# A change to a kernel

A Trainium2 kernel in raw Bass. Each change is traced through the code before it is run; then its result is given, and at the end why.

## The inputs

From the reference program:

~~~python
kernel_name = 'mk_metaformer_d1_conv_nchw128_r2_5d9802'
~~~

The reference program's inputs, by name, type and shape:

~~~text
x: float32 [4, 64, 32, 32]
L0_conv_wq: float32 [64, 64]
L0_conv_wk: float32 [64, 64]
L0_conv_wv: float32 [64, 64]
L0_conv_rel_x: float32 [4, 7]
L0_conv_rel_y: float32 [4, 7]
L0_ffn_ffn_w1: float32 [33, 19, 64, 256]
L0_ffn_ffn_b1: float32 [33, 19, 256]
L0_ffn_ffn_w2: float32 [33, 19, 256, 64]
L0_ffn_ffn_b2: float32 [33, 19, 64]
L0_ffn_wq: float32 [33, 19, 64, 64]
L0_ffn_wk: float32 [33, 19, 64, 64]
L0_ffn_wv: float32 [33, 19, 64, 64]
L0_ffn_wo: float32 [33, 19, 64, 64]
L0_ffn_attn_mask: bool [33, 19]
L0_ffn_ffn_mask: bool [33, 19]
~~~

## The kernel

This version passes the check below. Parts that the changes do not touch are left out, as marked.

~~~python
from contextlib import ExitStack
import concourse.bass as bass
from concourse import mybir
F32 = mybir.dt.float32
F32R = mybir.dt.float32r
I32 = mybir.dt.int32
U32 = mybir.dt.uint32
U8 = mybir.dt.uint8
ALU = mybir.AluOpType
ACT = mybir.ActivationFunctionType
X = mybir.AxisListType.X
P = 128
C = 64
HH, WW = 32, 32
NPOS = HH * WW
COLS = 2 * NPOS
KS, PAD = 7, 3
HP, WP = HH + 2 * PAD, WW + 2 * PAD
BR, BC = 8, 16
KR, KC = BR + KS - 1, BC + KS - 1
NKEY = KR * KC
NCH, CH = 3, 103
NPAIR = 16
XROW, YROW = 64, 96
TX, TY = 32 + KC - 1, 32 + KR - 1
NB, NOPS, HID = 33, 19, 256
NTILE = 16
NT = 2 * NTILE
# ... lines 29 to 37 stand in the diff
        def sb(name, shape, dt=F32):
            return ctx.enter_context(nc.sbuf_tensor(name, shape, dt))
        def sem(name):
            return ctx.enter_context(nc.semaphore(name))
        ps = ctx.enter_context(nc.psum_tensor("ps", [P, 8, 512], F32))
        eye = sb("eye", [P, P])
# ... lines 44 to 55 left out
        osum = tabs[:, 0:COLS]
# ... lines 57 to 60 left out
        xc = sb("xc", [P, COLS])
        sq = sb("sq", [P, COLS])
        h2 = sb("h2", [P, COLS])
        arena = sb("arena", [P, 2 * 2 * NKC * 512])
# ... lines 65 to 68 left out
        prt = arena.rearrange("p (a b c q) -> p a b c q", a=2, b=2, c=NKC)
# ... lines 70 to 81 left out
        ahead_i = sb("ahead_i", [NOPS, NB + 1], I32)
        table = sb("table", [1, NOPS * (NB + 1)], I32)
# ... lines 84 to 89 stand in the diff
        g_st = sb("g_st", [P, 2, 2, NPOS], F32R)
        h_f, g_f = h_st.bitcast(F32), g_st.bitcast(F32)
# ... lines 92 to 119 stand in the diff
                eng.alloc_register(f"{name}_{k}")
                for k in "op entry step cur last stride am fm n_att n_ffn event".split())
            for reg in (n_att, n_ffn, event, cur):
                eng.reg_mov(reg, 0)
            def sections():
                return eng.snap(n_att, min_val=0, max_val=NB) + eng.snap(n_ffn, min_val=0, max_val=NB)
            def load_next():
                eng.wait_ge(S["table_loaded"], 16)
                eng.wait_ge(S["decided"], sections() + 1)
                eng.sem_inc(S["passed"], 1)
                eng.load(op, idx8[0:1, 0:1])
                at = (eng.snap(op, min_val=0, max_val=NOPS - 1) * (NB + 1)
                      + eng.snap(cur, min_val=0, max_val=NB))
                eng.load(entry, table[0:1, bass.ds(at, 1)])
                eng.sem_inc(S["info_read"], 1)
# ... lines 135 to 152 left out
            def run(attention, feed_forward):
                eng.reg_mov(last, step)
                with eng.Fori(step, NB, stride):
                    run_event(attention, feed_forward)
                    eng.reg_alu(stride, step, last, op=ALU.subtract)
                    eng.reg_mov(last, step)
# ... lines 159 to 181 left out
            def attention(a, f, ev, row):
                sp.wait_ge(S["fold_d"], a + 1)
                sp.dma_start(wa[:], attn_pack[bass.ds(row, 1)].rearrange("o c k d -> (o c) k d")
                             ).then_inc(S["aw_loaded"], 16)
            def feed_forward(a, f, ev, row):
                sp.wait_ge(S["ffn_done"], f + 1)
                for h in range(2):
                    sp.dma_start(w1d[C * h:C * h + C, :],
                                 ffn_w1[bass.ds(row, 1)].rearrange("o c k -> (o c) k")
                                 ).then_inc(S["fw_loaded"], 16)
                sp.dma_start(w2p[:], ffn_pack[bass.ds(row, 1)].rearrange("o p k -> (o p) k")
                             ).then_inc(S["fw_loaded"], 16)
# ... lines 194 to 199 left out
                sp.sem_inc(S["passed"], 1)
# ... lines 201 to 205 left out
        def _(pool):
# ... lines 207 to 216 left out
            def stage(b2, hb, xb, p, early=False):
# ... lines 218 to 224 left out
                for h in range(2):
                    src = q_aug[:, bass.ds(2 * h + b2, 1), bass.ds(BR * hb, BR), BC * xb:BC * xb + BC]
                    ins = nc.gpsimd.tensor_tensor(
                        q_st[:, xb, h, :].rearrange("p (a r c) -> p a r c", a=1, c=BC), src,
                        ones_c[:].unsqueeze(2).unsqueeze(3).broadcast_to([P, 1, BR, BC]), ALU.mult)
                ins.then_inc(S["q_staged"], 1)
                if not early:
                    pool.wait_ge(S["v_turned"], p - 1)
                src = v_pad[:, bass.ds(b2, 1), bass.ds(BR * hb, KR), BC * xb:BC * xb + KC]
# ... lines 234 to 243 left out
            with pool.Fori(2, 8) as r:
                b2 = pool.snap(r // 4)
                hb = pool.snap(r % 4)
                for xb in range(2):
                    stage(b2, hb, xb, 2 * r + xb)
            def add_up(j):
# ... lines 250 to 271 stand in the diff
                nc.tensor.matmul(ps[:, j, :], centre_w[:], x2f[:, j * 512:j * 512 + 512],
                                 start=True, stop=True).then_inc(S["centred"], 1)
# ... lines 274 to 280 stand in the diff
                mm.then_inc(S["var_ready"], 1)
            def spread(k, j):
                pe.wait_ge(S["inv_ready"], 4 * k + j + 1)
                for odd in range(2):
                    for r in range(2):
                        mm = nc.tensor.matmul(ps[:, 4 + 2 * (j % 2) + r, P * odd:P * odd + P],
                                              spread_w[C * r:C * r + C, odd, :],
                                              sq[C * r:C * r + C, j * 512:j * 512 + P], start=True, stop=True)
                mm.then_inc(S["spread_ready"], 1)
# ... lines 290 to 293 left out
            for h in range(2):
                mm = nc.tensor.matmul(ps[C * h:C * h + C, 7, 0:TX + TY], wq_nat[:], rel_tab[:],
                                      start=True, stop=True)
            mm.then_inc(S["tab_ready"], 1)
# ... lines 298 to 415 left out
            def turn_row(bank, src=h2):
                nc.tensor.transpose(ps[0:1, bank, 0:P], src[:, 0:1], eye[:]).then_inc(S["row_turned"], 1)
# ... lines 418 to 423 left out
            pe.wait_ge(S["decided"], 1)
# ... lines 425 to 434 left out
            load_next, run, sections = routing(pe)
            load_next()
            variance(1, 3)
# ... lines 438 to 462 stand in the diff
                    mm.then_inc(S["vo_ready"], 1)
                def tile_scores(n):
# ... lines 465 to 472 stand in the diff
                        for part in range(2):
                            mm = nc.tensor.matmul(ps[:, 2 * h + c, :], g_st[:, b2, h, q0:q0 + P],
                                                  h_st[:, b2, h, part, c * 512:c * 512 + 512],
                                                  start=(part == 0), stop=(part == 1))
                    mm.then_inc(S["s_ready"], 1)
                def tile_turn(n):
                    pe.wait_ge(S["s_prob"], base + n + 1)
                    if n == 0:
                        pe.wait_ge(S["vo_copied"], 3 * a + 1)
                    else:
                        pe.wait_ge(S["s_pt"], base + n)
                    for c in range(NKC):
# ... lines 485 to 581 stand in the diff
        @block.scalar
        def _(act):
            def load_table(func):
                nc.scalar.activation(spare[:, 0:1], eps_c[:, 0:1], func)
            def square(k, j):
                act.wait_ge(S["centred"], 4 * k + j + 1)
                nc.scalar.activation(sq[:, j * 512:j * 512 + 512], ps[:, j, :],
                                     ACT.Square).then_inc(S["squared"], 1)
                nc.scalar.copy(xc[:, j * 512:j * 512 + 512], ps[:, j, :]).then_inc(S["centre_copied"], 1)
            def root(k, j):
                act.wait_ge(S["var_ready"], 4 * k + j + 1)
                nc.scalar.activation(sq[:, j * 512:j * 512 + P], ps[:, 4 + 2 * (j % 2), 0:P], ACT.Sqrt,
                                     bias=eps_c[:, k:k + 1]).then_inc(S["std_ready"], 1)
            act.dma_start(wq_nat[:], w_q).then_inc(S["t_loaded"], 16)
            act.dma_start(rel_tab[:], bias_tables).then_inc(S["t_loaded"], 16)
            act.dma_start(eye[:], ident).then_inc(S["eye_loaded"], 16)
# ... lines 598 to 647 left out
            def copy_turned(pp, p, early=False):
# ... lines 649 to 651 left out
                for h in range(2):
                    ins = nc.scalar.copy(prob_t[0:CH, pp, h, :, :],
                                         ps[0:CH, 4 + h, 0:NCH * P].rearrange("p (c q) -> p c q", c=NCH))
                ins.then_inc(S["pt_copied"], 1)
# ... lines 656 to 671 left out
            root(1, 1)
            square(1, 3)
# ... lines 674 to 699 stand in the diff
                                   ps[C * h:C * h + C, GBANK[2 * b2 + c], :]
                                   ).then_inc(S["g_high"], 1)
                def copy_values(i, b2, c0, bank, banks):
                    act.wait_ge(S["vo_ready"], 3 * a + i + 1)
                    nc.scalar.copy(vk[:, b2, c0:c0 + 4 * banks, :],
                                   ps[:, bank:bank + banks, :].rearrange("p b (c d) -> p (b c) d", c=4)
                                   ).then_inc(S["vo_copied"], 1)
                def exps(n):
                    act.wait_ge(S["s_negmax"], base + n + 1)
                    if n >= 2:
                        act.wait_ge(S["s_turned"], base + n - 1)
                    nc.scalar.activation(pr[:, n % 2, :], ps[:, 2 * (n % 2):2 * (n % 2) + 2, :],
# ... lines 712 to 742 stand in the diff
                    act.wait_ge(S["s_turned"], base + n + 1)
                    if n % 8 == 0 and n >= 16:
                        act.wait_ge(S["s_pv"], 4 * a + n // 8 - 1)
                    q0 = (n // 2 % 4) * P
                    nc.scalar.copy(prt[:, n // 8 % 2, n % 2, :, q0:q0 + P],
                                   ps[:, 4:6, :].rearrange("p b (c q) -> p (b c) q", c=4)
                                   ).then_inc(S["s_pt"], 1)
# ... lines 750 to 783 stand in the diff
            nc.vector.memset(idle_in[:], 0.0).then_inc(S["idle_set"], 1)
            nc.vector.memset(eps_c[:, 0:1], LN_C_EPS)
            nc.vector.memset(eps_c[:, 1:2], LN_T_EPS).then_inc(S["eps_set"], 1)
            dve.sem_inc(S["fold_d"], 1)
            dve.sem_inc(S["ffn_done"], 1)
            dve.wait_ge(S["mean_loaded"], 16)
            dve.wait_ge(S["eye_loaded"], 16)
            nc.vector.tensor_tensor(centre_w[:], eye[:], mean_w[:, 0:P], ALU.subtract).then_inc(S["centre_ready"], 1)
            def make_table():
                steps = [0]
                def step(ins):
                    steps[0] += 1
                    ins.then_inc(S["dve_step"], 1)
# ... lines 797 to 806 left out
                by, at = 1, 0
                while by < NB:
                    step(nc.vector.tensor_tensor(ahead[:, 1 - at, 0:NB], ahead[:, at, 0:NB],
                                                 ahead[:, at, by:by + NB], ALU.min))
                    by, at = 2 * by, 1 - at
                nc.vector.tensor_copy(ahead_i[:], ahead[:, at, 0:NB + 1]).then_inc(S["table_ready"], 1)
            def inverse(k, j):
# ... lines 814 to 826 stand in the diff
            scale(0, 1)
            inverse(0, 2)
            inverse(0, 3)
# ... lines 830 to 835 stand in the diff
                for h in range(2):
                    at = C * by_row + 32 * h
                    if not by_row:
                        dst = q_aug[XROW:XROW + 32, 2 * h:2 * h + 2, :, 8 * k:8 * k + 8].rearrange(
                            "p a r w -> p w a r")
                    else:
                        dst = q_aug[YROW:YROW + 32, 2 * h:2 * h + 2, 8 * k:8 * k + 8, :].rearrange(
                            "p a r w -> p r a w")
                    nc.vector.tensor_tensor(
                        dst, ps[at:at + 32, BBANK[k], :].rearrange("p (w a r) -> p w a r", w=8, a=2),
                        masks_xy[at:at + 32, 8 * k:8 * k + 8].unsqueeze(2).unsqueeze(3)
                        .broadcast_to([32, 8, 2, HH]), ALU.add).then_inc(S["bias_added"], 1)
            for k, by_row in ((0, 0), (0, 1), (1, 0), (2, 0), (3, 0)):
                add_bias(k, by_row)
            def maxima(pp, p):
                dve.wait_ge(S["scores_ready"], p + 1)
                nc.vector.tensor_reduce(negmax[:, pp, :], ps[:, 2 * pp:2 * pp + 2, 0:NKEY], X, ALU.max,
                                        negate=True).then_inc(S["negmax_ready"], 1)
            def normalise(pp, p):
                dve.wait_ge(S["exp_done"], p + 1)
                nc.vector.reciprocal(rinv[:, pp, :], rowsum[:, pp, :]).then_inc(S["rinv_ready"], 1)
                dve.wait_ge(S["rinv_ready"], p + 1)
                for h in range(2):
                    ins = nc.vector.tensor_scalar(prob[:, pp, h, 0:NKEY], prob[:, pp, h, 0:NKEY],
                                                  rinv[:, pp, h:h + 1], None, ALU.mult)
                ins.then_inc(S["probs_ready"], 1)
            def copy_values(pp, p, early=False):
                dve.wait_ge(S["v_turned"], p + 1)
                if not early:
                    dve.wait_ge(S["pv_done"], p - 1)
                nc.vector.tensor_copy(v_key[0:CH, pp, :, :],
                                      ps[0:CH, 6, 0:NCH * P].rearrange("p (c d) -> p c d", c=NCH)
                                      ).then_inc(S["vk_copied"], 1)
# ... lines 869 to 889 left out
            with dve.Fori(1, 7) as r:
                b2 = dve.snap(r // 4)
                hb = dve.snap(r % 4)
                for xb in range(2):
# ... lines 894 to 896 left out
                    copy_values(1 - xb, p + 1)
                    add_mixed(b2, hb, xb, p)
            def decide(n, bank, ev=None):
                dve.wait_ge(S["row_turned"], n + 1)
                if ev is not None:
                    dve.wait_ge(S["info_read"], readers * ev + readers)
                dve.sem_inc(S["passed"], 1)
                nc.vector.max(top8[:], ps[0:1, bank, 0:NOPS]).then_inc(S["op_max"], 1)
# ... lines 905 to 922 stand in the diff
            decide(0, 1)
# ... lines 924 to 946 stand in the diff
                    nc.vector.tensor_tensor(g_st[C * (1 - h):C * (1 - h) + C, b2, h, s],
                                            ps[C * h:C * h + C, GBANK[2 * b2 + c], :],
                                            g_f[C * h:C * h + C, b2, h, s], ALU.subtract
                                            ).then_inc(S["g_low"], 1)
                def maxima(n):
                    dve.wait_ge(S["s_ready"], base + n + 1)
                    nc.vector.tensor_reduce(negmax[:, 0, n % 2:n % 2 + 1],
                                            ps[:, 2 * (n % 2):2 * (n % 2) + 2, :],
                                            mybir.AxisListType.XY, ALU.max, negate=True
                                            ).then_inc(S["s_negmax"], 1)
                def normalise(n):
                    dve.wait_ge(S["s_exp"], base + n + 1)
                    nc.vector.reciprocal(rinv[:, 0, n % 2:n % 2 + 1], rowsum[:, 0, n % 2:n % 2 + 1]
                                         ).then_inc(S["s_rinv"], 1)
                    dve.wait_ge(S["s_rinv"], base + n + 1)
# ... lines 962 to 1041 stand in the diff
    key_onehot = np.zeros((C, HP, WP), np.float32)
    for r in range(KC):
# ... lines 1044 to 1057 left out
    for h in range(2):
        rows = slice(C * h, C * h + C)
        mean_mat[rows, rows] = 1.0 / C
        for slot in range(2):
            at = P + 32 * slot + 16 * slot + 8 * h
# ... lines 1063 to 1080 left out
        table, rel, period, length, at = ((0, rel_x, KC, TX, 0) if d < half else (1, rel_y, KR, TY, TX))
# ... lines 1082 to 1091 left out
    b2 = np.concatenate([flat(L0_ffn_ffn_b2)] * 2, axis=1)[:, :, None]
# ... lines 1093 to 1115 left out
~~~

## The check

Each version is built for the chip and then run in the instruction-level simulator with its race detector on. The run must end, and the outputs must be finite and agree with the reference within bounds. A version can fail by a data race, a semaphore race, a deadlock, NaN or inf, wrong values, a read of memory that it has not written, or a refusal by the build. The simulator fills memory that was never written with NaN and refuses most reads of bytes that still belong to an earlier tile.

## Change 1, to the kernel above

~~~diff
--- before.py
+++ after.py
@@ -29,9 +29,10 @@
 NKC = NPOS // P
 SCALE = float(C) ** -0.5
 LN_C_EPS, LN_T_EPS = 1e-6, 1e-5
-GBANK = (2, 6, 7, 6)
+GBANK = (2, 6, 6, 6)
 BBANK = (4, 5, 6, 7)
 W2COLS = 2 * C + 2 + 1
+TWICE = ((0, 0), (1, 0), (0, 1), (1, 1))
 def build(nc, x, w_qk, w_q, w_v, bias_tables, key_onehot, masks, ident, mean_mat, spread_mat, iotas,
           attn_mask, ffn_mask, attn_pack, ffn_w1, ffn_pack, out):
     with ExitStack() as ctx:
@@ -84,6 +85,7 @@
         top8 = sb("top8", [1, 8])
         idx8 = sb("idx8", [1, 8], U32)
         wa = sb("wa", [C, 4, C])
+        twice_w = sb("twice_w", [P, P])
         qk_bd = sb("qk_bd", [P, P])
         vo_bd = sb("vo_bd", [P, P])
         h_st = sb("h_st", [P, 2, 2, 2, NPOS], F32R)
@@ -92,28 +94,25 @@
         vk = sb("vk", [P, 2, NKC, P])
         pr = sb("pr", [P, 2, NPOS])
         w1d = sb("w1d", [P, HID])
-        w1_hi = sb("w1_hi", [P, HID], F32R)
-        w1_st = sb("w1_st", [P, HID], F32R)
         w2p = sb("w2p", [P, W2COLS])
-        hid = xc.rearrange("p (a b) -> p a b", a=4)
-        hid2 = sq.rearrange("p (a b) -> p a b", a=4)
+        hid = [arena[:, t * COLS:t * COLS + COLS].rearrange("p (a b) -> p a b", a=4) for t in range(2)]
         next_steps = nc.dram_tensor("next_steps", (NOPS, NB + 1), I32, kind="Internal").ap()
         names = """x0_loaded x1_loaded eye_loaded w_loaded c_loaded m_loaded t_loaded tabs_zeroed mean_loaded s_loaded zeroed w_zeroed eps_set
             idle_set centre_ready centred centre_copied squared var_ready std_ready normed tab_ready tab_copied qk_ready q_copied
             k_copied v_ready v_copied bias_ready bias_added q_staged v_staged scores_ready
             negmax_ready exp_done rinv_ready probs_ready probs_turned pt_copied v_turned
             vk_copied pv_done mixed spread_ready row_turned dve_step op_max decided passed
-            info_read section_done ffn_done table_ready table_spilled table_loaded
+            info_read ffn_done table_ready table_spilled table_loaded
             inv_ready aw_loaded fw_loaded fold_ready fold_a fold_d g_ready g_high g_low
             vo_ready vo_copied s_ready s_negmax s_exp s_rinv s_prob s_turned s_pt s_pv
-            a_stored w1_act w1_dve high_low_act high_low_dve hid_ready relu_act relu_dve
-            hid_down z_ready summed stored""".split()
+            h_ready twice_set twice_ready twice_high twice_low key_high key_twin key_low key_low_twin
+            hid_ready relu_act relu_dve hid_down summed stored""".split()
         S = {n: sem(n) for n in names}
         x_parts = [[x[2 * h + b2] for h in range(2)] for b2 in range(2)]
         o_parts = [[out[2 * h + b2].rearrange("c r w -> c (r w)") for h in range(2)] for b2 in range(2)]
         x2f = x2.rearrange("p a h w -> p (a h w)")
         block = ctx.enter_context(nc.Block())
-        readers = 5
+        readers = 4
         def routing(eng):
             name = eng.engine.name
             op, entry, step, cur, last, stride, am, fm, n_att, n_ffn, event = (
@@ -250,22 +249,9 @@
                 s = slice(j * 512, j * 512 + 512)
                 nc.gpsimd.tensor_tensor(osum[:, s], x2f[:, s], h2[:, s], ALU.add
                                         ).then_inc(S["summed"], 1)
-            load_next, run, sections = routing(pool)
-            load_next()
+            pool.wait_ge(S["h_ready"], 4)
             for j in range(4):
-                pool.wait_ge(S["normed"], 4 + j + 1)
                 add_up(j)
-            def attention(a, f, ev, row):
-                for j in range(4):
-                    pool.wait_ge(S["a_stored"], 4 * a + j + 1)
-                    pool.sem_inc(S["passed"], 1)
-                    add_up(j)
-            def feed_forward(a, f, ev, row):
-                for j in range(4):
-                    pool.wait_ge(S["z_ready"], 4 * f + j + 1)
-                    pool.sem_inc(S["passed"], 1)
-                    add_up(j)
-            run(attention, feed_forward)
         @block.tensor
         def _(pe):
             def centre(j):
@@ -274,7 +260,7 @@
             def variance(k, j):
                 pe.wait_ge(S["squared"], 4 * k + j + 1)
                 if j >= 2:
-                    pe.wait_ge(S["normed"], 4 * k + j - 1)
+                    pe.wait_ge(S["h_ready" if k else "normed"], j - 1)
                 for s in range(4):
                     mm = nc.tensor.matmul(ps[32 * s:32 * s + 32, 4 + 2 * (j % 2), 0:P], mean_w[:, P:P + 32],
                                           sq[:, j * 512 + P * s:j * 512 + P * s + P], start=True, stop=True)
@@ -438,25 +424,31 @@
             spread(1, 2)
             spread(1, 3)
             def attention(a, f, ev, row):
-                pe.wait_ge(S["normed"], 8)
+                base = pe.snap(NT * a)
+                chunks = pe.snap(4 * pe.snap(a + f))
                 pe.wait_ge(S["aw_loaded"], 16 * (a + 1))
+                pe.wait_ge(S["h_ready"], chunks + 3)
                 pe.sem_inc(S["passed"], 1)
                 for h in range(2):
-                    nc.tensor.matmul(ps[C * h:C * h + C, 0, 0:C], wa[:, 0, :], wa[:, 1, :],
+                    nc.tensor.matmul(ps[C * h:C * h + C, 2, 0:C], wa[:, 0, :], wa[:, 1, :],
                                      start=True, stop=True)
-                    mm = nc.tensor.matmul(ps[C * h:C * h + C, 1, 0:C], wa[:, 2, :], wa[:, 3, :],
+                    mm = nc.tensor.matmul(ps[C * h:C * h + C, 3, 0:C], wa[:, 2, :], wa[:, 3, :],
                                           start=True, stop=True)
                 mm.then_inc(S["fold_ready"], 1)
-                base = pe.snap(NT * a)
-                parts = pe.snap(16 * pe.snap(a + f))
+                def twice(c, bank):
+                    for h in range(2):
+                        mm = nc.tensor.matmul(ps[:, bank + h, :], twice_w[C * h:C * h + C, :],
+                                              h2[C * h:C * h + C, c * 512:c * 512 + 512],
+                                              start=True, stop=True)
+                    mm.then_inc(S["twice_ready"], 1)
                 def queries(b2, c):
-                    if (b2, c) == (1, 1):
-                        pe.wait_ge(S["g_low"], 8 * a + 4)
+                    if b2 == 1:
+                        pe.wait_ge(S["g_low"], 8 * a + 4 + 2 * c)
                     s0 = b2 * NPOS + c * 512
                     nc.tensor.matmul(ps[:, GBANK[2 * b2 + c], :], qk_bd[:], h2[:, s0:s0 + 512],
                                      start=True, stop=True).then_inc(S["g_ready"], 1)
-                def values(b2, chunks, bank):
-                    for i, c in enumerate(chunks):
+                def values(b2, cs, bank):
+                    for i, c in enumerate(cs):
                         s0 = b2 * NPOS + c * P
                         mm = nc.tensor.matmul(ps[:, bank + i // 4, (i % 4) * P:(i % 4) * P + P],
                                               h2[:, s0:s0 + P], vo_bd[:], start=True, stop=True)
@@ -465,8 +457,13 @@
                     b2, q0, h = n // NTILE, (n % NTILE) // 2 * P, n % 2
                     if n % 8 < 2:
                         pe.wait_ge(S["g_low"], 8 * a + 2 * (n // 8) + h + 1)
-                    if n % NTILE < 2:
-                        pe.wait_ge(S["high_low_act"], parts + 4 * (2 * b2 + 1) + 3 + h)
+                    if n < 2:
+                        pe.wait_ge(S["twice_low"], 4 * a + 3 + h)
+                    elif n % NTILE < 2:
+                        pe.wait_ge(S["key_high"], 4 * a + 3 + h)
+                        pe.wait_ge(S["key_twin"], 4 * a + 3 + h)
+                        pe.wait_ge(S["key_low"], 4 * a + 3 + h)
+                        pe.wait_ge(S["key_low_twin"], 4 * a + 3 + h)
                     if n >= 2:
                         pe.wait_ge(S["s_exp"], base + n - 1)
                     for c in range(2):
@@ -485,97 +482,93 @@
                         mm = nc.tensor.transpose(ps[:, 4 + c // 4, (c % 4) * P:(c % 4) * P + P],
                                                  pr[:, n % 2, c * P:c * P + P], eye[:])
                     mm.then_inc(S["s_turned"], 1)
-                def mix_chunk(k, c):
-                    g, cols = k // 2, slice(k % 2 * 256, k % 2 * 256 + 256)
-                    if c == 0:
-                        pe.wait_ge(S["s_pt"], base + 4 * k + 4)
-                        if k == 0:
-                            pe.wait_ge(S["g_low"], 8 * a + 6)
-                        if k == 2:
-                            pe.wait_ge(S["vo_copied"], 3 * a + 3)
-                        if k == 4:
-                            pe.wait_ge(S["decided"], a + f + 2)
-                        if k >= 4 and k % 2 == 0:
-                            pe.wait_ge(S["a_stored"], 4 * a + g - 1)
-                    for h in range(2):
-                        mm = nc.tensor.matmul(ps[C * h:C * h + C, 7 - g % 2, cols],
-                                              vk[:, k // 4, c, C * h:C * h + C],
-                                              prt[:, g % 2, h, c, cols],
-                                              start=(c == 0), stop=(c == NKC - 1))
-                    if k % 2 == 1 and c == NKC - 1:
+                def mix(j):
+                    g, cols = j // 4, slice(j % 4 * P, j % 4 * P + P)
+                    pe.wait_ge(S["s_pt"], base + 2 * j + 2)
+                    if j == 8:
+                        pe.wait_ge(S["vo_copied"], 3 * a + 3)
+                    if j % 4 == 0 and j > 0:
+                        pe.wait_ge(S["h_ready"], chunks + 4 + g)
+                    for c in range(NKC):
+                        for h in range(2):
+                            mm = nc.tensor.matmul(ps[C * h:C * h + C, 7, cols],
+                                                  vk[:, g // 2, c, C * h:C * h + C],
+                                                  prt[:, g % 2, h, c, cols],
+                                                  start=(c == 0), stop=(c == NKC - 1))
+                    if j % 4 == 3:
                         mm.then_inc(S["s_pv"], 1)
+                pe.wait_ge(S["h_ready"], chunks + 4)
+                twice(0, 4)
                 pe.wait_ge(S["fold_a"], a + 1)
-                pe.wait_ge(S["high_low_dve"], parts + 8)
                 queries(0, 0)
-                pe.wait_ge(S["fold_d"], a + 2)
-                pe.wait_ge(S["section_done"], a + f + 1)
-                values(0, range(NKC), 4)
+                twice(1, 6)
                 tile_scores(0)
                 tile_scores(1)
+                pe.wait_ge(S["fold_d"], a + 2)
+                values(0, range(NKC), 4)
                 for n in range(NT):
                     if n + 2 < NT:
                         tile_scores(n + 2)
-                    if n >= 4 and n % 4 > 0:
-                        mix_chunk(n // 4 - 1, n % 4 * 2)
+                    if n == NT - 1:
+                        mix(14)
                     tile_turn(n)
-                    if n == 0:
+                    if 3 <= n < NT - 1 and n % 2 == 1:
+                        mix((n - 3) // 2)
+                    if n == 1:
                         queries(0, 1)
-                    if n == 1:
+                    if n == 4:
                         queries(1, 0)
-                    if n == 3:
+                    if n == 6:
                         queries(1, 1)
-                    if n == 6:
+                    if n == 8:
                         pe.wait_ge(S["g_low"], 8 * a + 8)
                         values(1, range(4), 6)
-                    if n == 8:
+                    if n == 10:
                         pe.wait_ge(S["vo_copied"], 3 * a + 2)
                         values(1, range(4, NKC), 6)
-                    if n >= 4 and n % 4 == 0:
-                        mix_chunk(n // 4 - 1, 0)
-                    if n >= 4:
-                        mix_chunk(n // 4 - 1, n % 4 * 2 + 1)
                     if n == 14:
-                        pe.wait_ge(S["a_stored"], 4 * a + 1)
-                        turn_row(7)
-                for c in range(NKC):
-                    mix_chunk(NT // 4 - 1, c)
+                        pe.wait_ge(S["vo_copied"], 3 * a + 3)
+                        pe.wait_ge(S["h_ready"], chunks + 5)
+                        turn_row(6)
+                mix(15)
             def feed_forward(a, f, ev, row):
-                pe.wait_ge(S["normed"], 8)
-                pe.wait_ge(S["w1_act"], f + 1)
-                pe.wait_ge(S["w1_dve"], 2 * f + 2)
-                parts = pe.snap(16 * pe.snap(a + f))
-                def up(t):
-                    b2, s0 = t // 2, t % 2 * 512
+                chunks = pe.snap(4 * pe.snap(a + f))
+                pe.wait_ge(S["fw_loaded"], 48 * (f + 1))
+                def up(t, c):
+                    set0 = 4 * (t % 2)
+                    pe.wait_ge(S["h_ready"], chunks + t + 1)
                     for h in range(2):
-                        pe.wait_ge(S["high_low_act"], parts + 4 * t + 3 + h)
-                        if t > 0:
-                            pe.wait_ge(S["relu_act"], 8 * f + 2 * t - 1 + h)
-                            pe.wait_ge(S["relu_dve"], 8 * f + 2 * t - 1 + h)
-                        for c in range(2):
-                            for part in range(2):
-                                mm = nc.tensor.matmul(ps[:, 2 * h + c, :], w1_st[:, c * P:c * P + P],
-                                                      h_st[:, b2, h, part, s0:s0 + 512],
-                                                      start=(part == 0), stop=(part == 1))
-                        mm.then_inc(S["hid_ready"], 1)
+                        mm = nc.tensor.matmul(ps[:, set0 + 2 * h + c, :],
+                                              w1d[C * h:C * h + C, c * P:c * P + P],
+                                              h2[C * h:C * h + C, t * 512:t * 512 + 512],
+                                              start=True, stop=True)
+                    mm.then_inc(S["hid_ready"], 1)
                 def down(t):
-                    pe.wait_ge(S["relu_act"], 8 * f + 2 * t + 2)
-                    pe.wait_ge(S["relu_dve"], 8 * f + 2 * t + 2)
-                    src = hid if t % 2 == 0 else hid2
-                    for c in range(2):
+                    set0, first = 4 * (t % 2), t // 2
+                    for i in range(2):
+                        c = i ^ first
+                        pe.wait_ge(S["relu_act"], 8 * f + 2 * t + i + 1)
+                        pe.wait_ge(S["relu_dve"], 8 * f + 2 * t + i + 1)
                         for h in range(2):
-                            mm = nc.tensor.matmul(ps[C * h:C * h + C, 4 + t % 3, :],
-                                                  w2p[:, c * C:c * C + C], src[:, 2 * h + c, :],
-                                                  start=(c == 0), stop=(c == 1))
+                            mm = nc.tensor.matmul(ps[C * h:C * h + C, set0 + first, :],
+                                                  w2p[:, c * C:c * C + C], hid[t % 2][:, 2 * h + c, :],
+                                                  start=(i == 0), stop=(i == 1))
                     mm.then_inc(S["hid_down"], 1)
-                up(0)
-                up(1)
-                pe.wait_ge(S["section_done"], a + f + 1)
+                up(0, 0)
+                up(0, 1)
+                pe.wait_ge(S["h_ready"], chunks + 4)
+                up(1, 0)
+                up(1, 1)
                 down(0)
-                up(2)
+                up(2, 1)
+                pe.wait_ge(S["h_ready"], chunks + 5)
+                up(2, 0)
                 down(1)
-                pe.wait_ge(S["z_ready"], 4 * f + 1)
-                turn_row(7)
-                up(3)
+                turn_row(6)
+                up(3, 1)
+                pe.wait_ge(S["h_ready"], chunks + 6)
+                pe.wait_ge(S["decided"], a + f + 2)
+                up(3, 0)
                 down(2)
                 down(3)
             run(attention, feed_forward)
@@ -674,26 +667,14 @@
             root(1, 2)
             root(1, 3)
             load_table(ACT.Exp)
-            def high(t, h):
-                rows = slice(C * h, C * h + C)
-                nc.scalar.copy(h_st[rows, t // 2, h, 0, t % 2 * 512:t % 2 * 512 + 512],
-                               h2[rows, t * 512:t * 512 + 512]).then_inc(S["high_low_act"], 1)
-            def low(parts, t, h):
-                act.wait_ge(S["high_low_dve"], parts + 4 * t + 2 + 2 * h)
-                s = slice(t % 2 * 512, t % 2 * 512 + 512)
-                nc.scalar.copy(h_st[C * (1 - h):C * (1 - h) + C, t // 2, h, 1, s],
-                               h_f[C * h:C * h + C, t // 2, h, 1, s]).then_inc(S["high_low_act"], 1)
             load_next, run, sections = routing(act)
             load_next()
-            for t in range(2):
-                act.wait_ge(S["normed"], 4 + t + 1)
-                high(t, 0)
-                high(t, 1)
-                low(0, t, 0)
-                low(0, t, 1)
             def attention(a, f, ev, row):
                 base = act.snap(NT * a)
-                parts = act.snap(16 * act.snap(a + f))
+                def twice_high(c, h, bank):
+                    act.wait_ge(S["twice_ready"], 2 * a + c + 1)
+                    nc.scalar.copy(h_st[:, 0, h, 0, c * 512:c * 512 + 512], ps[:, bank + h, :]
+                                   ).then_inc(S["twice_high"], 1)
                 def query_high(b2, c, h):
                     act.wait_ge(S["g_ready"], 4 * a + 2 * b2 + c + 1)
                     nc.scalar.copy(g_st[C * h:C * h + C, b2, h, c * 512:c * 512 + 512],
@@ -712,31 +693,38 @@
                                          ACT.Exp, bias=negmax[:, 0, n % 2:n % 2 + 1],
                                          accum_out=rowsum[:, 0, n % 2:n % 2 + 1]
                                          ).then_inc(S["s_exp"], 1)
+                def key_high(c, h):
+                    rows, s0 = slice(C * h, C * h + C), c * 512
+                    nc.scalar.copy(h_st[rows, 1, h, 0, s0:s0 + 512], h2[rows, NPOS + s0:NPOS + s0 + 512]
+                                   ).then_inc(S["key_high"], 1)
+                def key_low_twin(c, h):
+                    s = slice(c * 512, c * 512 + 512)
+                    act.wait_ge(S["key_low"], 4 * a + 2 * c + h + 1)
+                    nc.scalar.copy(h_st[C * (1 - h):C * (1 - h) + C, 1, h, 1, s],
+                                   h_f[C * h:C * h + C, 1, h, 1, s]).then_inc(S["key_low_twin"], 1)
                 act.wait_ge(S["fold_ready"], a + 1)
                 for h in range(2):
                     ins = nc.scalar.mul(qk_bd[C * h:C * h + C, C * h:C * h + C],
-                                        ps[C * h:C * h + C, 0, 0:C], SCALE)
+                                        ps[C * h:C * h + C, 2, 0:C], SCALE)
                 ins.then_inc(S["fold_a"], 1)
+                twice_high(0, 0, 4)
                 query_high(0, 0, 0)
+                twice_high(1, 0, 6)
+                twice_high(0, 1, 4)
                 query_high(0, 0, 1)
+                twice_high(1, 1, 6)
                 exps(0)
                 copy_values(0, 0, 0, 4, 2)
-                def next_high(t, h):
-                    act.wait_ge(S["a_stored"], 4 * a + t + 1)
-                    high(t, h)
-                between = {1: lambda: (query_high(0, 1, 0), query_high(0, 1, 1)),
-                           2: lambda: (query_high(1, 0, 0), query_high(1, 0, 1)),
-                           3: lambda: high(2, 0),
-                           4: lambda: (query_high(1, 1, 0), query_high(1, 1, 1)),
-                           5: lambda: high(2, 1), 7: lambda: copy_values(1, 1, 0, 6, 1),
-                           8: lambda: low(parts, 2, 0),
-                           9: lambda: (copy_values(2, 1, 4, 6, 1), low(parts, 2, 1)),
-                           10: lambda: (high(3, 0), high(3, 1)),
-                           12: lambda: low(parts, 3, 0), 13: lambda: low(parts, 3, 1),
-                           16: lambda: next_high(0, 0), 17: lambda: next_high(0, 1),
-                           18: lambda: low(parts + 16, 0, 0), 19: lambda: low(parts + 16, 0, 1),
-                           23: lambda: next_high(1, 0), 24: lambda: next_high(1, 1),
-                           25: lambda: low(parts + 16, 1, 0), 26: lambda: low(parts + 16, 1, 1)}
+                between = {0: lambda: (key_high(0, 0), key_high(0, 1)),
+                           2: lambda: (query_high(0, 1, 0), query_high(0, 1, 1)),
+                           3: lambda: key_high(1, 0),
+                           4: lambda: (query_high(1, 0, 0), query_high(1, 0, 1)),
+                           6: lambda: (query_high(1, 1, 0), query_high(1, 1, 1)),
+                           7: lambda: key_high(1, 1),
+                           8: lambda: copy_values(1, 1, 0, 6, 1),
+                           10: lambda: (copy_values(2, 1, 4, 6, 1), key_low_twin(0, 0)),
+                           11: lambda: key_low_twin(0, 1),
+                           12: lambda: key_low_twin(1, 0), 13: lambda: key_low_twin(1, 1)}
                 for n in range(NT):
                     if n + 1 < NT:
                         exps(n + 1)
@@ -750,34 +738,26 @@
                     if n in between:
                         between[n]()
             def feed_forward(a, f, ev, row):
-                act.wait_ge(S["normed"], 8)
                 act.wait_ge(S["fw_loaded"], 48 * (f + 1))
-                nc.scalar.copy(w1_st[0:C, :], w1d[0:C, :]).then_inc(S["w1_act"], 1)
-                parts = act.snap(16 * act.snap(a + f))
-                def relu(t, h):
-                    dst = hid if t % 2 == 0 else hid2
-                    act.wait_ge(S["hid_ready"], 8 * f + 2 * t + h + 1)
+                def relu(t, i):
+                    c = i ^ (t // 2)
+                    act.wait_ge(S["hid_ready"], 8 * f + 2 * t + i + 1)
                     if t >= 2:
                         act.wait_ge(S["hid_down"], 4 * f + t - 1)
-                    nc.scalar.activation(dst[:, 2 * h, :], ps[:, 2 * h, :], ACT.Relu,
-                                         bias=w2p[:, 2 * C:2 * C + 1]).then_inc(S["relu_act"], 1)
-                for t in range(2):
+                    nc.scalar.activation(hid[t % 2][:, c, :], ps[:, 4 * (t % 2) + c, :], ACT.Relu,
+                                         bias=w2p[:, 2 * C + c:2 * C + c + 1]).then_inc(S["relu_act"], 1)
+                def store(t):
+                    act.wait_ge(S["hid_down"], 4 * f + t + 1)
+                    act.wait_ge(S["summed"], 4)
+                    nc.scalar.activation(h2[:, t * 512:t * 512 + 512], ps[:, 4 * (t % 2) + t // 2, :],
+                                         ACT.Identity, bias=w2p[:, 2 * C + 2:2 * C + 3]
+                                         ).then_inc(S["h_ready"], 1)
+                for t in range(4):
                     relu(t, 0)
-                    if t == 0:
-                        act.wait_ge(S["section_done"], a + f + 1)
-                    high(t + 2, 0)
-                    high(t + 2, 1)
-                    low(parts, t + 2, 0)
                     relu(t, 1)
-                    low(parts, t + 2, 1)
-                for t in range(2):
-                    relu(t + 2, 0)
-                    relu(t + 2, 1)
-                    act.wait_ge(S["z_ready"], 4 * f + t + 1)
-                    high(t, 0)
-                    high(t, 1)
-                    low(parts + 16, t, 0)
-                    low(parts + 16, t, 1)
+                    if t > 0:
+                        store(t - 1)
+                store(3)
             run(attention, feed_forward)
         @block.vector
         def _(dve):
@@ -814,13 +794,13 @@
                 rstd = sq[:, j * 512:j * 512 + P]
                 dve.wait_ge(S["std_ready"], 4 * k + j + 1)
                 nc.vector.reciprocal(rstd, rstd).then_inc(S["inv_ready"], 1)
-            def scale(k, j):
+            def scale(k, j, done="normed"):
                 at, bank = j * 512, 4 + 2 * (j % 2)
                 dve.wait_ge(S["centre_copied"], 4 * k + j + 1)
                 dve.wait_ge(S["spread_ready"], 4 * k + j + 1)
                 nc.vector.tensor_tensor(h2[:, at:at + 512].rearrange("p (b q) -> p b q", b=2),
                                         xc[:, at:at + 512].rearrange("p (b q) -> p b q", b=2),
-                                        ps[:, bank:bank + 2, 0:256], ALU.mult).then_inc(S["normed"], 1)
+                                        ps[:, bank:bank + 2, 0:256], ALU.mult).then_inc(S[done], 1)
             inverse(0, 0)
             inverse(0, 1)
             scale(0, 0)
@@ -830,6 +810,11 @@
             scale(0, 2)
             scale(0, 3)
             make_table()
+            for h in range(2):
+                for at in range(2):
+                    ins = nc.vector.tensor_copy(twice_w[C * h:C * h + C, C * at:C * at + C],
+                                                eye[C * h:C * h + C, C * h:C * h + C])
+            ins.then_inc(S["twice_set"], 1)
             dve.wait_ge(S["c_loaded"], 16 * 5)
             def add_bias(k, by_row):
                 dve.wait_ge(S["bias_ready"], k + 1)
@@ -905,18 +890,6 @@
                 dve.wait_ge(S["op_max"], n + 1)
                 dve.sem_inc(S["passed"], 1)
                 nc.vector.max_index(idx8[:], top8[:], ps[0:1, bank, 0:NOPS]).then_inc(S["decided"], 1)
-            def high_low(parts, t, h):
-                rows = slice(C * h, C * h + C)
-                s, cols = slice(t % 2 * 512, t % 2 * 512 + 512), slice(t * 512, t * 512 + 512)
-                nc.vector.tensor_copy(h_st[C * (1 - h):C * (1 - h) + C, t // 2, h, 0, s],
-                                      h2[rows, cols]).then_inc(S["high_low_dve"], 1)
-                dve.wait_ge(S["high_low_act"], parts + 4 * t + 1 + h)
-                nc.vector.tensor_tensor(h_st[rows, t // 2, h, 1, s], h2[rows, cols],
-                                        h_f[rows, t // 2, h, 0, s], ALU.subtract
-                                        ).then_inc(S["high_low_dve"], 1)
-            def first_parts(j):
-                dve.wait_ge(S["normed"], 5)
-                high_low(0, 0, j)
             normalise(1, 15)
             copy_values(1, 15)
             add_mixed(1, 3, 0, 14)
@@ -924,23 +897,22 @@
             add_mixed(1, 3, 1, 15)
             inverse(1, 0)
             inverse(1, 1)
-            scale(1, 0)
-            scale(1, 1)
+            scale(1, 0, "h_ready")
+            scale(1, 1, "h_ready")
             inverse(1, 2)
+            inverse(1, 3)
+            scale(1, 2, "h_ready")
+            scale(1, 3, "h_ready")
             load_next, run, sections = routing(dve)
             load_next()
-            first_parts(0)
-            inverse(1, 3)
-            scale(1, 2)
-            scale(1, 3)
-            first_parts(1)
-            dve.wait_ge(S["normed"], 8)
-            dve.sem_inc(S["section_done"], 1)
-            high_low(0, 1, 0)
-            high_low(0, 1, 1)
             def attention(a, f, ev, row):
                 base = dve.snap(NT * a)
-                parts = dve.snap(16 * dve.snap(a + f))
+                chunks = dve.snap(4 * dve.snap(a + f))
+                def twice_low(c, h, bank):
+                    s = slice(c * 512, c * 512 + 512)
+                    dve.wait_ge(S["twice_high"], 4 * a + TWICE.index((c, h)) + 1)
+                    nc.vector.tensor_tensor(h_st[:, 0, h, 1, s], ps[:, bank + h, :], h_f[:, 0, h, 0, s],
+                                            ALU.subtract).then_inc(S["twice_low"], 1)
                 def query_low(b2, c, h):
                     dve.wait_ge(S["g_high"], 8 * a + 4 * b2 + 2 * c + h + 1)
                     s = slice(c * 512, c * 512 + 512)
@@ -962,80 +934,81 @@
                     nc.vector.tensor_scalar(pr[:, n % 2, :], pr[:, n % 2, :],
                                             rinv[:, 0, n % 2:n % 2 + 1], None, ALU.mult
                                             ).then_inc(S["s_prob"], 1)
+                def split_key(c, h):
+                    rows, s0 = slice(C * h, C * h + C), c * 512
+                    s, cols = slice(s0, s0 + 512), slice(NPOS + s0, NPOS + s0 + 512)
+                    nc.vector.tensor_copy(h_st[C * (1 - h):C * (1 - h) + C, 1, h, 0, s], h2[rows, cols]
+                                          ).then_inc(S["key_twin"], 1)
+                    dve.wait_ge(S["key_high"], 4 * a + 2 * c + h + 1)
+                    nc.vector.tensor_tensor(h_st[rows, 1, h, 1, s], h2[rows, cols],
+                                            h_f[rows, 1, h, 0, s], ALU.subtract).then_inc(S["key_low"], 1)
                 def store(g):
+                    s = slice(g * 512, g * 512 + 512)
                     dve.wait_ge(S["s_pv"], 4 * a + g + 1)
-                    dve.wait_ge(S["summed"], 4 * dve.snap(a + f) + g + 1)
-                    nc.vector.tensor_copy(h2[:, g * 512:g * 512 + 512], ps[:, 7 - g % 2, :]
-                                          ).then_inc(S["a_stored"], 1)
+                    dve.wait_ge(S["summed"], 4)
+                    nc.vector.tensor_copy(h2[:, s], ps[:, 7, :]).then_inc(S["h_ready"], 1)
+                    dve.wait_ge(S["h_ready"], chunks + 5 + g)
+                    nc.vector.tensor_tensor(osum[:, s], h2[:, s], x2f[:, s], ALU.add).then_inc(S["summed"], 1)
                 dve.wait_ge(S["fold_ready"], a + 1)
                 for h in range(2):
                     ins = nc.vector.tensor_copy(vo_bd[C * h:C * h + C, C * h:C * h + C],
-                                                ps[C * h:C * h + C, 1, 0:C])
+                                                ps[C * h:C * h + C, 3, 0:C])
                 ins.then_inc(S["fold_d"], 1)
+                twice_low(0, 0, 4)
                 query_low(0, 0, 0)
+                twice_low(1, 0, 6)
+                twice_low(0, 1, 4)
                 query_low(0, 0, 1)
+                twice_low(1, 1, 6)
                 maxima(0)
                 maxima(1)
-                def next_high_low(t, h):
-                    dve.wait_ge(S["a_stored"], 4 * a + t + 1)
-                    high_low(parts + 16, t, h)
-                between = {2: lambda: (query_low(0, 1, 0), query_low(0, 1, 1)),
-                           3: lambda: (query_low(1, 0, 0), query_low(1, 0, 1)),
-                           5: lambda: (query_low(1, 1, 0), query_low(1, 1, 1)),
-                           7: lambda: high_low(parts, 2, 0), 8: lambda: high_low(parts, 2, 1),
-                           11: lambda: high_low(parts, 3, 0), 12: lambda: high_low(parts, 3, 1),
-                           13: lambda: store(0), 15: lambda: decide(a + f + 1, 7, ev),
-                           17: lambda: next_high_low(0, 0), 18: lambda: next_high_low(0, 1),
-                           21: lambda: store(1),
-                           24: lambda: next_high_low(1, 0), 25: lambda: next_high_low(1, 1),
-                           29: lambda: store(2)}
-                for n in range(NT):
+                between = {2: lambda: split_key(0, 0),
+                           4: lambda: (query_low(0, 1, 0), query_low(0, 1, 1)),
+                           5: lambda: (query_low(1, 0, 0), query_low(1, 0, 1)),
+                           6: lambda: split_key(0, 1),
+                           7: lambda: (query_low(1, 1, 0), query_low(1, 1, 1)),
+                           10: lambda: (split_key(1, 0), split_key(1, 1)),
+                           11: lambda: store(0), 15: lambda: decide(a + f + 1, 6, ev),
+                           19: lambda: store(1), 26: lambda: store(2)}
+                normalise(0)
+                for n in range(1, NT, 2):
                     normalise(n)
+                    if n + 1 < NT:
+                        maxima(n + 1)
+                    if n in between:
+                        between[n]()
                     if n + 2 < NT:
                         maxima(n + 2)
-                    if n in between:
-                        between[n]()
+                    if n + 1 < NT:
+                        normalise(n + 1)
+                    if n + 1 in between:
+                        between[n + 1]()
                 store(3)
-                dve.wait_ge(S["a_stored"], 4 * a + 4)
-                dve.sem_inc(S["section_done"], 1)
             def feed_forward(a, f, ev, row):
+                chunks = dve.snap(4 * dve.snap(a + f))
                 dve.wait_ge(S["fw_loaded"], 48 * (f + 1))
-                nc.vector.tensor_copy(w1_hi[C:P, :], w1d[C:P, :]).then_inc(S["w1_dve"], 1)
-                dve.wait_ge(S["w1_dve"], 2 * f + 1)
-                nc.vector.tensor_tensor(w1_st[C:P, :], w1d[C:P, :], w1_hi[C:P, :].bitcast(F32),
-                                        ALU.subtract).then_inc(S["w1_dve"], 1)
-                parts = dve.snap(16 * dve.snap(a + f))
-                def relu(t, h):
-                    dst = hid if t % 2 == 0 else hid2
-                    dve.wait_ge(S["hid_ready"], 8 * f + 2 * t + h + 1)
-                    nc.vector.tensor_scalar(dst[:, 2 * h + 1, :], ps[:, 2 * h + 1, :],
-                                            w2p[:, 2 * C + 1:2 * C + 2], 0.0, ALU.add, ALU.max
+                def relu(t, i):
+                    c = i ^ (t // 2)
+                    dve.wait_ge(S["hid_ready"], 8 * f + 2 * t + i + 1)
+                    if t >= 2:
+                        dve.wait_ge(S["hid_down"], 4 * f + t - 1)
+                    nc.vector.tensor_scalar(hid[t % 2][:, 2 + c, :], ps[:, 4 * (t % 2) + 2 + c, :],
+                                            w2p[:, 2 * C + c:2 * C + c + 1], 0.0, ALU.add, ALU.max
                                             ).then_inc(S["relu_dve"], 1)
-                def store(t):
-                    dve.wait_ge(S["hid_down"], 4 * f + t + 1)
-                    dve.wait_ge(S["summed"], 4 * dve.snap(a + f) + t + 1)
-                    nc.vector.tensor_scalar(h2[:, t * 512:t * 512 + 512], ps[:, 4 + t % 3, :],
-                                            w2p[:, 2 * C + 2:2 * C + 3], None, ALU.add
-                                            ).then_inc(S["z_ready"], 1)
+                def add_up(t):
+                    s = slice(t * 512, t * 512 + 512)
+                    dve.wait_ge(S["h_ready"], chunks + 5 + t)
+                    nc.vector.tensor_tensor(osum[:, s], h2[:, s], x2f[:, s], ALU.add).then_inc(S["summed"], 1)
                 for t in range(4):
                     relu(t, 0)
-                    if t < 2:
-                        high_low(parts, t + 2, 0)
                     relu(t, 1)
-                    if t < 2:
-                        high_low(parts, t + 2, 1)
                     if t == 2:
-                        decide(a + f + 1, 7, ev)
+                        decide(a + f + 1, 6, ev)
                     if t > 0:
-                        store(t - 1)
-                    if t >= 2:
-                        dve.wait_ge(S["z_ready"], 4 * f + t - 1)
-                        high_low(parts + 16, t - 2, 0)
-                        high_low(parts + 16, t - 2, 1)
-                store(3)
-                dve.wait_ge(S["z_ready"], 4 * f + 4)
+                        add_up(t - 1)
+                dve.wait_ge(S["h_ready"], chunks + 8)
                 dve.sem_inc(S["ffn_done"], 1)
-                dve.sem_inc(S["section_done"], 1)
+                add_up(3)
             run(attention, feed_forward)
 def constants():
     import numpy as np
~~~

### Trace

1. Hunks in order.
- Constants: `GBANK` becomes (2,6,6,6); `TWICE` is new.
- Buffers: `twice_w` is added, `w1_hi` and `w1_st` go, and `hid` moves from `xc`/`sq` to columns 0..4095 of `arena`.
- Names: `section_done`, `a_stored` and `z_ready` go; `h_ready`, `twice_*` and `key_*` come. `readers` is 4.
- Pool: it adds up once and no longer routes.
- PE: `variance` waits `h_ready`. Attention folds into banks 2,3, twice uses banks 4..7, and `mix` uses bank 7. Feed-forward uses two sets of four banks.
- ACT: `twice_high`, `key_high`, `key_low_twin`, a relu for h=0, and the h2 store.
- DVE: `twice_low`, `split_key`, stores with the osum add, a reordered normalise loop, and a relu for h=1.

2. Start-up. `scale(1, j, "h_ready")` gives h_ready 1..4. `variance(1,2)` waits 1 and `variance(1,3)` waits 2, both met before DVE reaches `inverse(1, 2)`. DVE now runs all scales before its `load_next()`. PE runs `load_next()` before `variance(1,3)` and needs `decided` 1, which `decide(0, 1)` gives earlier on DVE. There is no cycle. Loaders are SP, PE, ACT and DVE, so `readers = 4` agrees with `readers * ev + readers`.

3. Does PE read `twice_w` unguarded? Nothing printed waits on `twice_set`. PE waits `h_ready` ≥ chunks+4 before `twice(0, 4)`, and the first four `h_ready` increments, always in that count, sit on DVE instructions issued after the copies. The Trainium skill's PSUM page states that VectorE's queue is strict FIFO and that engine-attached increments fire at completion. The later completion covers the copies. `eye_loaded` was waited on by DVE earlier.

4. Fold banks. PE writes banks 2,3 after h_ready chunks+3. In the first section bank 3 was last read by ACT's `square(1, 3)`, issued before `root(1, 2)`, on which scale(1,2) depends. After a feed-forward, `store(2)` read bank 1 and the relus of t=2 ended before `down(2)`. After attention, `mix(15)` waited for s_pt base+32, so tile 31 is finished. All are free.

5. Twice. Banks 4,5 and 6,7 are written after chunks+4, when `store(3)` (bank 7, or bank 5 after feed-forward) is complete. ACT's order is (0,0),(1,0),(0,1),(1,1), which is `TWICE`, so `TWICE.index((c, h)) + 1` gives 1,2,3,4. `tile_scores(0)` waits twice_low 3 and needs 2; `tile_scores(1)` waits 4 and needs 4. ACT and DVE meet in one bank only across `twice_high`, so no collision remains there. Query reads of bank 2 use rows 0..63 against 64..127, different quadrants.

6. `tile_scores(1)` writes bank 3 before PE's `fold_d` wait. Could DVE still be reading the fold there? It waits g_low 8a+2, produced by `query_low(0, 0, 1)`, issued on DVE after the `vo_bd` copy. That closes it. `values(0, range(NKC), 4)` then writes banks 4,5, whose readers ended at twice_low 4a+4.

7. Bank 6. `queries(0,1)` at n=1; `queries(1,0)` at n=4 waits g_low 4; `queries(1,1)` at n=6 waits 6; values at n=8 waits 8; values at n=10 waits vo_copied 3a+2; `turn_row(6)` waits 3a+3 and chunks+5. Every reader is covered.

8. Mix. j=0 runs at n=3 with s_pt base+2. j=4 at n=11 waits chunks+5, from `store(0)` at DVE slot 11, which needs s_pv 1 from mix(3) at n=9. DVE reaches slot 11 after maxima(12), whose scores are issued at PE n=10. j=8 at n=19 waits store(1) in slot 19, fed by mix(7) at n=17. j=12 at n=27 waits store(2) in slot 26, fed by mix(11) at n=25. mix(14) comes in n=31 and mix(15) last, so 16 mixes and four s_pv. ACT's prt reuse at n=16 waits s_pv 1, which means slot 0 has been read.

9. DVE loop. n=1: normalise(1), maxima(2), maxima(3), normalise(2). negmax slot 1 is overwritten after s_exp 2, and scores(3) needs only s_exp 2 and turn(0). In the middle, maxima(16) needs scores(16) at PE n=14, which waits for 3 of each key count. `key_low_twin(1, 0)` is in ACT slot 12 and `split_key(1, 1)` in DVE slot 10, both reachable. decide in slot 15 needs the row turned at the end of PE n=14, whose turn needs normalise(14), issued earlier. The last trip, n=31, does normalise(31) and then store(3).

10. Key half: ACT writes rows h of part 0, DVE the other rows, DVE the low on rows h, ACT its twin. `dve.wait_ge(S["key_high"], 4 * a + 2 * c + h + 1)` and the matching key_low wait order these. The matrix content equals that of the removed `high_low`.

11. Feed-forward banks. up(0) fills 0..3, up(1) fills 4..7 after chunks+4. down(0) reuses bank 0 after relu i=0; `store(0)` reads it; up(2,1) takes 1,3; up(2,0) takes 0,2 after chunks+5. down(1) uses bank 4, the row turn bank 6, up(3,1) banks 5,7; up(3,0) takes 4,6 after chunks+6 and `decided` a+f+2. With `c = i ^ (t // 2)`, the relus for t=2,3 take c=1 first, matching the issue order. Sums use banks 1 and 5. relu t≥2 waits hid_down 4f+t-1, which is down(t-2).

12. Does the next feed-forward's up(0,1) hit bank 1 while ACT's `store(2)` reads it? `store(2)` comes after relu(3,1), and PE's down(3) waits only for the relus. chunks+1 is already met. However PE waits `fw_loaded` 48*(f+1). SP issues those loads after `ffn_done` f+1, raised after `dve.wait_ge(S["h_ready"], chunks + 8)`. So both stores are complete. If attention follows instead, chunks+3 covers store(2). This also protects w1d and w2p.

13. Arena. prt to hid: relu follows hid_ready, which PE raises after mix(15). hid to prt: ACT follows s_turned, after the last down. Lines giving arena's first-phase aliases are left out; the printed attention code already overwrites the arena.

14. h2 and osum. Pool's four reads precede any store through `wait_ge(S["summed"], 4)`. DVE's final osum read of chunk 3 precedes its next relus, on which ACT's next store depends through hid_down. Each section still adds four to `summed`. h_ready changes producer only across PE waits, so its counts cannot mix. SP's closing wait is left out; the total is unchanged.

15. Operands: 64-row matmuls start at partitions 0 or 64, outputs are one fp32 bank, and Pool touches only SBUF. Buffers shrink by 1.5 KiB.

16. Weighing: no fault was found. The riskiest access is PE's write of bank 1 in back-to-back feed-forward sections, closed by the `fw_loaded` wait through `ffn_done`. Left-out lines could matter if they still use removed names. The forecast is a pass.

Verdict before the run: it passes the check (chance of passing: 88 in 100).

### Result

The version passed the check. It also gave the right result on a Trainium2 chip.

## Why change 1 passed

A near version failed with a data race:

~~~text
RaceCondition: Single-core race (core 0)
WRITE(w2p) without proper synchronization with prior op READ(w2p) which is Activation instruction #135, but this WRITE is only synchronized with Activation instructions through #134. The current op is SDMA packets on HWDGE queue of SP (qSPDynamicHW) engines 0,1,2,3,4,5,6,7,8,9,10,11,12,13,14,15 (#24 on engine 0).
Prior Instruction I-2510 : ACT Activation wait:S[summed]>=4 out=[dt.float32@h2_set+1536:[[2048, 128], [1, 512]]] in=[dt.float32@ps_set+2560:[[4096, 128], [1, 512]], dt.float32@w2p_set+130:[[131, 128], [1, 1]], 1, 0] func=ActivationFunctionType.Identity  update:S[h_ready]++1
[cut]
~~~

From that version to this one:

~~~diff
--- before.py
+++ after.py
@@ -1007,5 +1007,5 @@
                     if t > 0:
                         add_up(t - 1)
-                dve.wait_ge(S["hid_down"], 4 * f + 4)
+                dve.wait_ge(S["h_ready"], chunks + 8)
                 dve.sem_inc(S["ffn_done"], 1)
                 add_up(3)
~~~

The riskiest spot is the end of `feed_forward`. ACT's `store(3)` takes its bias from `w2p[:, 2 * C + 2:2 * C + 3]`, while SP reloads `w2p` for a later feed-forward after only `sp.wait_ge(S["ffn_done"], f + 1)`. The line that keeps this right is DVE's `dve.wait_ge(S["h_ready"], chunks + 8)` before `dve.sem_inc(S["ffn_done"], 1)`. The fourth store of the section brings `h_ready` to chunks+8, so the bias has been read before SP may write.

The near version waited for `hid_down` 4f+4. PE raises that at `down(3)`, before ACT runs `store(3)`. Its message names that store as Activation instruction #135: output at h2+1536 (chunk 3), input at ps+2560 (bank 5), `w2p` column 130 (2C+2). SP's write was ordered only through #134.

The rule is the message's: a DMA write must be ordered after the prior read. That the queue is FIFO and that updates fire on completion comes from the Trainium skill's PSUM page.

The next feed-forward's bank 1 matmul stays behind ACT's `store(2)` in both versions. PE's `pe.wait_ge(S["fw_loaded"], 48 * (f + 1))` leads back to `ffn_done`, and DVE raises that only after `add_up(2)`, which waits for `h_ready` chunks+7, the count of `store(2)`.

The trace in hindsight. The forecast was right. Step 12 decided it: it followed `fw_loaded`, `ffn_done` and `h_ready` chunks+8 to both late stores and added that this protects w2p, which is where the near version failed. Step 16 names the bank 1 write as riskiest; the near run broke on w2p instead, and the bank 1 write did not need the chunks+8 wait, since `add_up(2)` already orders `store(2)` before `ffn_done`. Recounted: 16 mixes with four `s_pv`, stores 0, 1 and 2 in slots 11, 19 and 26, banks 1 and 5 for the late sums, and 2048 bytes removed against 512 added, hence 1.5 KiB less. Step 13 (first-phase arena aliases) and step 14 (SP's closing wait) touch left-out lines. The simulator pass settles both for the checker, and the chip run showed a right result.

To carry over. When a result's evacuation moves to another engine, check that the semaphore releasing its weight or bias buffer for reload follows the last read by that engine (here ACT's bias read in `store(3)`), not merely the last matmul.
